# A change to a kernel

A Trainium2 kernel in Tile. Each change is traced through the code before it is run; then its result is given, and at the end why.

## The inputs

From the reference program:

~~~python
kernel_name = 'mk_sandwich_d1_jaxref_r8_993c89'
~~~

The reference program's inputs, by name, type and shape:

~~~text
L0_attn_hidden_states: float32 [32, 256, 128]
L0_attn_encoder_hidden_states: float32 [1, 256, 128]
L0_attn_scorer_logits: float32 [1, 256]
L0_attn_ln1_g: float32 [128]
L0_attn_ln1_b: float32 [128]
L0_attn_c_attn_w: float32 [128, 384]
L0_attn_c_attn_b: float32 [384]
L0_attn_attn_proj_w: float32 [128, 128]
L0_attn_attn_proj_b: float32 [128]
L0_attn_lnx_g: float32 [128]
L0_attn_lnx_b: float32 [128]
L0_attn_q_attn_w: float32 [128, 128]
L0_attn_q_attn_b: float32 [128]
L0_attn_x_kv_w: float32 [128, 256]
L0_attn_x_kv_b: float32 [256]
L0_attn_x_proj_w: float32 [128, 128]
L0_attn_x_proj_b: float32 [128]
L0_attn_ln2_g: float32 [128]
L0_attn_ln2_b: float32 [128]
L0_attn_fc_w: float32 [128, 512]
L0_attn_fc_b: float32 [512]
L0_attn_mlp_proj_w: float32 [512, 128]
L0_attn_mlp_proj_b: float32 [128]
L0_ffn_gate_w: float32 [128, 8]
L0_ffn_gate_b: float32 [8]
L0_ffn_sw1: float32 [1, 128, 256]
L0_ffn_sb1: float32 [1, 256]
L0_ffn_sw2: float32 [1, 128, 128]
L0_ffn_sb2: float32 [1, 128]
L0_ffn_rw1: float32 [8, 128, 256]
L0_ffn_rb1: float32 [8, 256]
L0_ffn_rw2: float32 [8, 128, 128]
L0_ffn_rb2: float32 [8, 128]
~~~

## The kernel

This version passes the check below. Parts that the changes do not touch are left out, as marked.

~~~python
from contextlib import ExitStack
import concourse.bass as bass
import concourse.tile as tile
from concourse import mybir
from concourse._compat import with_exitstack
from concourse.masks import make_identity
F32 = mybir.dt.float32
BF16 = mybir.dt.bfloat16
AF = mybir.ActivationFunctionType
ALU = mybir.AluOpType
AX = mybir.AxisListType
PSUM = bass.MemoryType.PSUM
P = 128
D = 128
S = 256
NH = 16
HD = 8
NG = 4
NJ = 4
FF = 512
NE = 8
EPS = 1e-5
SCALE = HD ** -0.5
NEG = -1e30
LAG = 13
V_BUFS = 4
QK_BUFS = 4
AHEAD = 8
SOON = 2
COLS = ["ln1_g", "ln1_b", "lnx_g", "lnx_b", "ln2_g", "ln2_b", "bq", "bk", "bqx", "bkx", "bv", "bvx"]
C_FC = len(COLS)
C_B1 = C_FC + FF // P
NCOL = C_B1 + 2 * (NE + 1)
R_BO, R_BOX, R_BM, R_SC = 0, D, 2 * D, 3 * D
R_GB = R_SC + S
NROW = R_GB + NE
@with_exitstack
def transformer_moe_kernel(ctx: ExitStack, tc: tile.TileContext, ins, out: bass.AP):
    nc = tc.nc
    x_in = ins["x"]
    NT = x_in.shape[0] // P
    NB = NT // 2
    const = ctx.enter_context(tc.tile_pool(name="const", bufs=1))
    h_all = const.tile([P, NT, D], F32, name="h_all")
    xv = x_in.rearrange("(n p) d -> p n d", p=P)
    cols = const.tile([P, NCOL], F32, name="cols")
    nc.scalar.dma_start(out=cols, in_=ins["cols"])
    rows = const.tile([P, NROW], F32, name="rows")
    def weight(name, shape, src, eng):
        t = const.tile(shape, F32, name=name)
        eng.dma_start(out=t, in_=src)
        return t
# ... lines 53 to 58 left out
    wqx = weight("wqx", [P, D], ins["q_attn_w"], nc.scalar)
    def col(i):
        return cols[:, i : i + 1]
    c_of = {n: col(i) for i, n in enumerate(COLS)}
    def row(at, n):
        return rows[:, at : at + n]
    ident = const.tile([P, P], F32, name="ident")
    make_identity(nc, ident)
    ident_b = const.tile([P, P], BF16, name="ident_b")
    make_identity(nc, ident_b)
    nhalf = const.tile([P, 4], F32, name="nhalf")
    nc.gpsimd.memset(nhalf, -0.5)
    strips = const.tile([P, 9 * P + 2 * 32], BF16, name="strips")
    eyes = strips[:, 0 : 9 * P].rearrange("p (a n) -> p a n", n=P)
    eye = eyes[:, 0:4, :]
    eye_q = {False: eye, True: eyes[:, 4:9, :]}
    tri_q, tri_k = strips[:, 9 * P : 9 * P + 32], strips[:, 9 * P + 32 : 9 * P + 64]
    q_spare = {cross: const.tile([HD, S], BF16, name=f"q_spare{int(cross)}") for cross in (False, True)}
    k_spare = const.tile([HD, 3, S], BF16, name="k_spare")
    parts = const.tile([1, 3, S], BF16, name="parts")
    mod32 = const.tile([P, 3 * NJ], F32, name="mod32")
    div32 = const.tile([P, 4], F32, name="div32")
    pick = const.tile([P, NJ, P], BF16, name="pick")
    def spares():
        for cross, t in q_spare.items():
            nc.gpsimd.memset(t, 0.0)
            nc.gpsimd.affine_select(out=t, in_=t, compare_op=ALU.is_ge, fill=NEG, base=2 * cross,
                                    pattern=[[1, S]], channel_multiplier=-32)
        nc.gpsimd.memset(q_spare[True][0:1], 1.0)
        nc.gpsimd.memset(k_spare, 0.0)
        first = k_spare[:, 0, :]
# ... lines 90 to 94 left out
    def diagonals():
        nc.gpsimd.memset(strips[0:32], 0.0)
        for t, n, base in ((eye, 4, 0), (eye_q[True], 5, -2)):
            nc.gpsimd.affine_select(out=t[0:32], in_=t[0:32], compare_op=ALU.not_equal, fill=1.0, base=base,
                                    pattern=[[32, n], [-1, P]], channel_multiplier=1)
        for t, m in ((tri_q, 1), (tri_k, -1)):
            nc.gpsimd.affine_select(out=t[0:32], in_=t[0:32], compare_op=ALU.is_ge, fill=NEG, base=0,
                                    pattern=[[-m, 32]], channel_multiplier=m)
        for g in range(1, NG):
            nc.sync.dma_start(out=strips[32 * g : 32 * g + 32], in_=strips[0:32])
    def logit_parts():
        left = const.tile([1, S], F32, name="left")
        nc.vector.tensor_scalar(left, rows[0:1, R_SC : R_SC + S], -3e38, None, ALU.max)
        for i in range(3):
            nc.vector.tensor_copy(parts[:, i, :], left)
            if i < 2:
                nc.vector.tensor_tensor(left, left, parts[:, i, :], ALU.subtract)
    def picks():
        nc.vector.tensor_reduce(
            mod32, ident.rearrange("p (t r) -> p r t", r=32)[:, 0 : 3 * NJ, :], AX.X, ALU.add)
        nc.vector.tensor_reduce(div32, ident.rearrange("p (t r) -> p t r", r=32), AX.X, ALU.add)
        pick_j = const.tile([P, NJ], F32, name="pick_j")
        nc.vector.tensor_reduce(pick_j, mod32.rearrange("p (t j) -> p j t", j=NJ), AX.X, ALU.add)
        nc.vector.tensor_copy(pick, pick_j.unsqueeze(2).to_broadcast([P, NJ, P]))
    bqs = const.tile([P, 2], F32, name="bqs")
# ... lines 120 to 122 left out
    def bank(name, dtype=F32, n=512):
        return rings["ps"].tile([P, n], dtype, tag="ps", name=name)
    out_bias = {cross: const.tile([P, 1, D], F32, name=f"out_bias{int(cross)}") for cross in (False, True)}
    def out_biases():
        for cross, name, w, at in ((False, "bv", wo, R_BO), (True, "bvx", wox, R_BOX)):
            wide = const.tile([P, P], F32, name=f"{name}_wide")
            nc.vector.tensor_copy(wide, c_of[name].to_broadcast([P, P]))
            pb = bank("pb")
            nc.tensor.matmul(pb[:, 0:D], lhsT=wide, rhs=w, start=True, stop=True)
            nc.vector.tensor_tensor(out_bias[cross][:, 0, :], pb[:, 0:D], row(at, D), ALU.add)
    def moments(pool, srcs, tag):
        n = len(srcs)
        st = pool.tile([P, n, 6], F32, tag=f"st{tag}", name="st")
        mv = pool.tile([P, n, 2], F32, tag=f"mv{tag}", name="mv")
        for i, s in enumerate(srcs):
            nc.vector.bn_stats(st[:, i, :], s)
            nc.vector.bn_aggr(mv[:, i, :], st[:, i, :])
        return mv
    def rsqrt(pool, mv, mul, add, tag):
        n = mv.shape[1]
        r = pool.tile([P, n], F32, tag=f"r{tag}", name="r")
        nc.gpsimd.tensor_scalar(r, mv[:, :, 1], mul, add, ALU.mult, ALU.add)
        nc.gpsimd.tensor_tensor(r, r, nhalf[:, 0:n], ALU.pow)
        return r
    def normed(dst, src, mv, r, i):
        nc.vector.tensor_scalar(dst, src, mv[:, i, 0:1], r[:, i : i + 1], ALU.subtract, ALU.mult)
    with ExitStack() as actx:
        rings["sc"] = actx.enter_context(tc.tile_pool(name="ps_sc", bufs=2, space=PSUM))
        rings["ps"] = actx.enter_context(tc.tile_pool(name="ps_a", bufs=4, space=PSUM))
        wk = actx.enter_context(tc.tile_pool(name="wk", bufs=3))
        wl = actx.enter_context(tc.tile_pool(name="wl", bufs=5))
        wtp = actx.enter_context(tc.tile_pool(name="wtp", bufs=1))
        kx = actx.enter_context(tc.tile_pool(name="kx", bufs=1))
        dram = actx.enter_context(tc.tile_pool(name="dram", bufs=1, space=bass.MemoryType.DRAM))
        def transposed(srcs, g, b, dst):
            pt = bank("pt_x")
            for i, s in enumerate(srcs):
                nc.tensor.transpose(pt[:, i * P : (i + 1) * P], s, ident)
            n = len(srcs) * P
            if g is None:
                nc.scalar.copy(dst, pt[:, 0:n])
            else:
                nc.scalar.activation(dst, pt[:, 0:n], AF.Identity, bias=b, scale=g)
        def query_rows(name):
            return dram.tile([NJ, 32, 4, S], BF16, name=name)
        def key_rows(name):
            return dram.tile([NJ, 32, 4, 3, S], BF16, name=name)
# ... lines 170 to 172 left out
        def fill_spare(d, src):
            n = len(src.shape) - 1
            if n == 1:
                to = d.rearrange("c (g d) i t -> d (c g) i t", d=HD)[:, :, 3, :]
                nc.sync.dma_start(out=to, in_=src.unsqueeze(1).to_broadcast([HD, NJ * NG, S]))
            else:
                to = d.rearrange("c (g d) i j t -> d (c g) i (j t)", d=HD)[:, :, 3, :]
                nc.sync.dma_start(out=to, in_=src.rearrange("d j t -> d (j t)").unsqueeze(1).to_broadcast([HD, NJ * NG, 3 * S]))
        def projected(*todo):
# ... lines 182 to 185 left out
            x = wk.tile([P, n, S], F32, tag="qk", name="qk", bufs=2)
            for i, (_, _, bias, scale, _) in enumerate(todo):
                nc.scalar.activation(x[:, i, :], pq[:, i * S : i * S + S], AF.Identity, bias=bias, scale=scale)
            p = wk.tile([P, n, 3, S], BF16, tag="qkp", name="qkp", bufs=2)
# ... lines 190 to 200 left out
        def load_queries(t, d):
            nc.sync.dma_start(out=t, in_=d.rearrange("c m i t -> (m i) c t"))
        def load_keys(t, d):
            nc.sync.dma_start(out=t.rearrange("p c j t -> p c (j t)"), in_=d.rearrange("c m i j t -> (m i) c (j t)"))
        qs = {cross: [kx.tile([P, NJ, S], BF16, name=f"qs{int(cross)}{i}") for i in range(QK_BUFS)]
              for cross in (False, True)}
        krs = [kx.tile([P, NJ, 3, S], BF16, name=f"kr{i}") for i in range(QK_BUFS)]
        krx = kx.tile([P, NJ, 3, S], BF16, name="krx")
        WINDOW = (0, 32, 82, 114)
        VW = 164
        def of_heads(t, n):
            return t.rearrange("p s (j x) -> p s j x", x=41)[:, :, :, 0:n]
        def values(w, xT, dst):
            pv = bank("pv")
            for t in range(2):
                nc.tensor.matmul(pv[:, t * D : (t + 1) * D], lhsT=xT[:, t * P : (t + 1) * P], rhs=w,
                                 start=True, stop=True)
            for t in range(2):
                nc.scalar.copy(of_heads(dst[:, t], HD),
                               pv[:, t * D : (t + 1) * D].rearrange("p (s j d) -> p s j d", j=NJ, d=HD))
        v_pads = [kx.tile([P, 2, NG, VW], F32, name=f"vpad{i}") for i in range(V_BUFS)]
        v_cross = kx.tile([P, 2, NG, VW], F32, name="vpadx")
        def value_frame(t):
            nc.vector.memset(t, 0.0)
            for kb in range(2):
                nc.vector.memset(of_heads(t[:, kb], HD + 1)[:, :, :, HD : HD + 1], 1.0)
        mps = {}
        for cross in (False, True):
            for qb in range(2):
                for i in range(2):
                    mps[cross, qb, i] = kx.tile([P, NG, 32], BF16, name=f"mparts{int(cross)}{qb}{i}")
        def max_frames(cross):
            for qb in range(2):
                for i in range(2):
                    nc.gpsimd.memset(mps[cross, qb, i], 0.0)
        encT = kx.tile([P, S], F32, name="encT")
        def encoder_rows():
            fill_spare(kx_rows, k_spare)
            to = kx_rows.rearrange("c (g d) i j t -> d (c g) i (j t)", d=HD)[0:1, :, 3, :]
            nc.sync.dma_start(out=to, in_=parts.rearrange("d j t -> d (j t)").unsqueeze(1).to_broadcast([1, NJ * NG, 3 * S]))
        def encoder_turned():
            transposed([enc[:, 0, :], enc[:, 1, :]], None, None, encT)
        def encoder_keys():
            projected((wkvx[:, 0:D], encT, c_of["bkx"], 1.0, kx_rows))
            load_keys(krx, kx_rows)
        def encoder_values():
            value_frame(v_cross)
            values(wkvx[:, D : 2 * D], encT, v_cross)
        held = {}
        def take(key, x):
            assert key not in held, key
            held[key] = x
        def give(key, x):
            assert held.pop(key) is x
        class Attention:
            def __init__(self, b, cross):
                self.b, self.cross = b, cross
                self.hs = [h_all[:, 2 * b + t, :] for t in range(2)]
                self.ms, self.mp, self.wts, self.avs, self.done = {}, {}, {}, {}, 0
            def load(self):
                self.x = wl.tile([P, 2, D], F32, tag="x", name="x")
                nc.sync.dma_start(out=self.x, in_=xv[:, 2 * self.b : 2 * self.b + 2, :])
            def spares(self):
                i = self.b % QK_BUFS
                fill_spare(q_rows[self.cross][i], q_spare[self.cross])
                if not self.cross:
                    fill_spare(k_rows[i], k_spare)
            def normed_in(self):
                self.xn = wk.tile([P, 2, D], F32, tag="xn", name="xn")
                if self.cross:
                    mv = moments(wk, self.hs, "a")
                    r = rsqrt(wk, mv, 1.0, EPS, "a")
                    for t in range(2):
                        normed(self.xn[:, t, :], self.hs[t], mv, r, t)
                else:
                    xs = [self.x[:, t, :] for t in range(2)]
                    mv = moments(wk, xs, "a")
                    r1 = rsqrt(wk, mv, 1.0, EPS, "a")
                    r2 = rsqrt(wk, mv, 1.0 + EPS, EPS * EPS, "b")
                    for t in range(2):
                        normed(self.xn[:, t, :], xs[t], mv, r2, t)
                        nc.gpsimd.tensor_scalar(self.hs[t], xs[t], mv[:, t, 0:1], r1[:, t : t + 1],
                                                ALU.subtract, ALU.mult)
            def biased(self):
                h = h_all[:, 2 * self.b : 2 * self.b + 2, :]
                nc.gpsimd.tensor_tensor(h, h, out_bias[self.cross].to_broadcast([P, 2, D]), ALU.add)
            def turned(self):
                self.xT = wk.tile([P, S], F32, tag="xT", name="xT")
                n = "lnx" if self.cross else "ln1"
                transposed([self.xn[:, 0, :], self.xn[:, 1, :]], c_of[n + "_g"], c_of[n + "_b"], self.xT)
            def projections(self):
                i = self.b % QK_BUFS
# ... lines 293 to 306 left out
            def values(self):
                take(("v", self.b % V_BUFS), self)
                self.vp = v_pads[self.b % V_BUFS]
                if self.b < V_BUFS:
                    value_frame(self.vp)
                values(wqkv[:, 2 * D : 3 * D], self.xT, self.vp)
            def query_halves(self):
                out = []
                for qb in range(2):
                    n = 4 if qb == 0 and not self.cross else 2
                    out += [(qb, range(j, j + n), gp) for j in range(0, NJ, n) for gp in range(2)]
                return out
            def maxima(self, qb, js, gp):
                nk = S if qb else (P + 2 if self.cross else P)
                n = len(js)
                if qb not in self.ms:
                    self.ms[qb] = wl.tile([P, NG, NJ], F32, tag="m", name="m")
                m = self.ms[qb]
                work = {}
                t4 = rings["sc"].tile([P, 2, 512], F32, tag="sc", name="sc")[:, :, 0 : n * nk].rearrange(
                    "p g (c k) -> p g c k", k=nk)
                for g in (2 * gp, 2 * gp + 1):
                    st = slice(32 * g, 32 * g + 32)
                    t3 = t4[:, g % 2]
                    todo = [(nk, t3[:, c, :], self.qs[st, j, qb * P : qb * P + P], self.kr[st, j, part, 0:nk],
# ... lines 332 to 338 left out
                def after():
                    nc.vector.tensor_reduce(m[:, 2 * gp : 2 * gp + 2, js[0] : js[0] + n], t4, AX.X, ALU.max, negate=True)
                return work, after
            def split(self, qb):
                m = self.ms[qb]
                mp = self.mp[qb] = mps[self.cross, qb, self.b % 2]
                r = wk.tile([P, NG, NJ], F32, tag="mr", name="mr")
                for i in range(3):
                    p = mp[:, :, NJ * i : NJ * i + NJ]
                    nc.gpsimd.tensor_copy(p, m if i == 0 else r)
                    if i < 2:
                        nc.gpsimd.tensor_tensor(r, m if i == 0 else r, p, ALU.subtract)
            def turned_maxima(self, qb):
                if qb == 0:
                    self.mT = wl.tile([P, S], BF16, tag="mT", name="mT")
                pt = bank("pt_m", BF16, P)
                nc.tensor.transpose(pt, self.mp[qb].rearrange("p g r -> p (g r)"), ident_b)
                nc.scalar.copy(self.mT[:, qb * P : qb * P + P], pt)
            def key_halves(self):
                out = []
                for kb in range(2):
                    n = 4 if kb and not self.cross else 2
                    out += [(kb, range(j, j + n), gp) for j in range(0, NJ, n) for gp in range(2)]
                return out
            def queries(self, kb):
                q0 = 0 if kb == 0 else (P - 2 if self.cross else P)
                return q0, S - q0
            def weights(self, kb, js, gp):
# ... lines 367 to 387 left out
                def after():
                    for g, t in tiles:
                        cols, bufs = (512, 18) if n * nq > 260 else (260, 8)
                        w = wtp.tile([P, cols], F32, tag=f"wt{cols}", name="wt", bufs=bufs)
                        nc.scalar.activation(w[:, 0 : n * nq], t, AF.Exp)
                        for c, j in enumerate(js):
                            self.wts[kb, g, j] = w[:, c * nq : (c + 1) * nq]
                    self.done += 1
                    if self.done == len(self.key_halves()):
                        give(("qs", self.cross, self.b % QK_BUFS), self)
                        if not self.cross:
                            give(("kr", self.b % QK_BUFS), self)
                return work, after
            def weighted(self, qb):
# ... lines 402 to 414 left out
                avs = self.avs[qb] = wk.tile([P, 2, P], F32, tag="avs", name="avs", bufs=6)
# ... lines 416 to 420 left out
            def back(self):
# ... lines 422 to 425 left out
                rec = wk.tile([P, 2, 2, NG, 2], F32, tag="rec", name="rec")
                self.a = wk.tile([P, 2, NG, NJ, HD], F32, tag="a", name="a")
# ... lines 428 to 433 left out
            def turned_back(self):
                pt = bank("pt_a")
                for t in range(2):
                    nc.tensor.transpose(pt[:, t * P : t * P + P],
                                        self.a[:, t].rearrange("p s j d -> p (s j d)"), ident)
                self.aT = wk.tile([P, S], F32, tag="aT", name="aT")
                nc.scalar.copy(self.aT, pt[:, 0:S])
            def joined(self):
                po = bank("po")
                for t in range(2):
                    nc.tensor.matmul(po[:, t * D : t * D + D], lhsT=self.aT[:, t * P : t * P + P],
                                     rhs=wox if self.cross else wo, start=True, stop=True)
                nc.vector.tensor_tensor(h_all[:, 2 * self.b : 2 * self.b + 2, :],
                                        po[:, 0 : 2 * D].rearrange("p (t d) -> p t d", t=2),
                                        h_all[:, 2 * self.b : 2 * self.b + 2, :], ALU.add)
        def issue(*works):
# ... lines 450 to 454 left out
            while todo:
                g = min(todo, key=lambda g: done[g])
                cost, dst, lhsT, rhs, start = todo[g].pop(0)
                done[g] += cost + 8
                nc.tensor.matmul(dst, lhsT=lhsT, rhs=rhs, start=start, stop=False, skip_group_check=True)
                if not todo[g]:
                    del todo[g]
        pairs = [(Attention(b, False), Attention(b, True)) for b in range(NB)]
        def planned(taken):
            extra, filled, by_query, by_key, first, joined, free = {}, {}, {}, {}, {}, {}, {}
            def on(step, f, *args):
                extra.setdefault(step, []).append((f, args))
            def full(step, cost, f, *args, reach=10):
                def price(e):
                    return max(0, filled.get(e, 0) + cost - 2.3) + 0.5 * (e in taken) + 0.02 * (e - step)
                e = min(range(step + step % 2, max(step + step % 2, step + reach) + 1, 2), key=price)
                filled[e] = filled.get(e, 0) + cost
                on(e, f, *args)
                return e
            def columns(step, f, *args):
                e = step + step % 2
                own.add(e)
                on(e, f, *args)
                return e
            own = set()
            at = begun = ended = 0
            cross = True
            while ended < NB:
                ready = ended < begun and first[ended] <= at
                cross = begun == NB or (ready and not cross) or begun - ended == AHEAD
                if cross:
                    x = pairs[ended][1]
                    at = max(at, first[ended])
                    ended += 1
                else:
                    x = pairs[begun][0]
                    begun += 1
                qk, v = (x.cross, "qk", x.b % QK_BUFS), (x.cross, "v", x.b % V_BUFS)
                at = max(at, free.get(qk, -99) + 10)
                at += at % 2
                halves, keys = x.query_halves(), x.key_halves()
                s = at
                at += len(halves)
                if not x.cross:
                    on(s - 28, x.load)
                lead = min(24, s - joined[x.b] - 2) if x.cross else 24
                on(s - lead, x.normed_in)
                if x.b < QK_BUFS:
                    on(s - 23, x.spares)
                on(s + 2, x.biased)
                e = max(s - lead + 4, free.get(qk, -99) - 2)
                e = full(e, 0.5, x.turned, reach=s - 10 - e)
                e = max(e + 2, free.get(qk, -99))
                e = full(e, 0.6 if x.cross else 1.1, x.projections, reach=s - 8 - e)
                assert e <= s - 8, (e, s)
                if not x.cross:
                    full(max(e + 2, free.get(v, -99)), 0.55, x.values)
                for i, h in enumerate(halves):
                    by_query[s + i] = (x, h)
                for qb in range(2):
                    last = s + max(i for i, h in enumerate(halves) if h[0] == qb)
                    on(last + 1, x.split, qb)
                    e = full(last + 3, 0.13, x.turned_maxima, qb, reach=s + LAG - last - 4)
                    assert e < s + LAG
                for i, h in enumerate(keys):
                    by_key[s + LAG + i] = (x, h)
                end = s + LAG + len(keys)
                free[qk] = end + 1
                half = end if x.cross else s + LAG + sum(h[0] == 0 for h in keys)
                e = columns(half + 1, x.weighted, 0)
                e = columns(max(e + 2, end + 1), x.weighted, 1)
                free[v] = e + 2
                e = full(e + 2, 0.5, x.back)
                e = full(e + 2, 0.25, x.turned_back)
                e = full(e + 2, 0.6, x.joined)
                joined[x.b] = e
                first[x.b] = e + (26 if x.b >= SOON else 16)
            on(-24, spares)
            on(-21, diagonals)
            on(-19, max_frames, False)
            on(-17, picks)
            on(-15, out_biases)
            full(-5, 0.5, encoder_turned, reach=2)
            on(-5, logit_parts)
            on(-4, encoder_rows)
            full(-2, 0.4, encoder_keys, reach=2)
            full(0, 0.4, encoder_values)
            on(2, max_frames, True)
            return extra, by_query, by_key, own
        own = set()
        for _ in range(4):
            extra, by_query, by_key, own = planned(own)
        with tc.manual_schedule(engines={mybir.EngineType.PE}):
            s = min(extra) // 2 * 2 - 1
            while s <= max(extra):
                works = []
                for t in (s, s + 1):
                    works += [x.maxima(*h) for x, h in [by_query[t]]] if t in by_query else []
                    works += [x.weights(*h) for x, h in [by_key[t]]] if t in by_key else []
                issue(*[w for w, _ in works])
                for _, after in works:
# ... lines 556 to 560 left out
    rings["ps"] = ctx.enter_context(tc.tile_pool(name="ps", bufs=8, space=PSUM))
    late = ctx.enter_context(tc.tile_pool(name="late", bufs=1))
    x_all = late.tile([P, NT, D], F32, name="x_all")
    wfc = late.tile([P, FF], F32, name="wfc")
    nc.sync.dma_start(out=wfc, in_=ins["fc_w"])
    wmlp = late.tile([P, FF // P, D], F32, name="wmlp")
    nc.sync.dma_start(out=wmlp, in_=ins["mlp_proj_w"].rearrange("(c p) d -> p c d", p=P))
    wgate = late.tile([P, NE], F32, name="wgate")
    nc.sync.dma_start(out=wgate, in_=ins["gate_w"])
    for i in range(0, NT, 8):
        nc.sync.dma_start(out=x_all[:, i : i + 8, :], in_=xv[:, i : i + 8, :])
    w1 = late.tile([P, NE + 1, 2 * D], F32, name="w1")
    w2 = late.tile([P, NE + 1, D], F32, name="w2")
    nc.sync.dma_start(out=w1[:, 0:NE, :], in_=ins["rw1"].rearrange("e d f -> d e f"))
    nc.sync.dma_start(out=w1[:, NE, :], in_=ins["sw1"])
    nc.sync.dma_start(out=w2[:, 0:NE, :], in_=ins["rw2"].rearrange("e f d -> f e d"))
    nc.sync.dma_start(out=w2[:, NE, :], in_=ins["sw2"])
    xnT = h_all.rearrange("p n d -> p (n d)")
    lg = late.tile([P, NT, NE], F32, name="lg")
    CH = 4
    NCH = NT // CH
    cwp = late.tile([P, NT, 32], BF16, name="cwp")
    nc.gpsimd.memset(cwp, 0.0)
    nc.gpsimd.memset(cwp[:, :, 3 * NE : 3 * NE + 1], 1.0)
    rank = late.tile([P, NE], F32, name="rank")
    for e in range(NE):
        nc.gpsimd.memset(rank[:, e : e + 1], float(NE - e))
    sel_e = late.tile([P, NE], F32, name="sel_e")
    nc.vector.tensor_reduce(
        sel_e, ident.rearrange("p (t r) -> p r t", r=32)[:, 0:NE, :], AX.X, ALU.add)
    for i in range(1, 3):
        more = late.tile([P, NE], F32, name=f"sel_{i}")
        nc.vector.tensor_reduce(
            more, ident.rearrange("p (t r) -> p r t", r=32)[:, NE * i : NE * i + NE, :], AX.X, ALU.add)
        nc.vector.tensor_tensor(sel_e, sel_e, more, ALU.add)
    sel = late.tile([P, NE, P], BF16, name="sel")
    nc.vector.tensor_copy(sel, sel_e.unsqueeze(2).to_broadcast([P, NE, P]))
    bias2 = late.tile([P, D], F32, name="bias2")
    nc.gpsimd.memset(bias2, 0.0)
    for t in range(4):
        for i in range(3):
            at = 32 * t + NE * i
            nc.sync.dma_start(out=bias2[at : at + NE, :], in_=ins["rb2"])
        nc.sync.dma_start(out=bias2[32 * t + 3 * NE : 32 * t + 3 * NE + 1, :], in_=ins["sb2"])
    bias3 = late.tile([P, 3, D], BF16, name="bias3")
    def in_parts(eng, dst, src):
        for i in range(3):
            eng.tensor_copy(dst[i], src)
            if i < 2:
                eng.tensor_tensor(src, src, dst[i], ALU.subtract)
    in_parts(nc.gpsimd, [bias3[:, i, :] for i in range(3)], bias2)
    GC = 4
    def choose(pool, k):
        n = GC * CH
        t0 = k * n
        def big_t(name):
            return pool.tile([P, n, NE], F32, tag=name, name=name)
        def small_t(name):
            return pool.tile([P, n], F32, tag=name, name=name)
        def bc(a):
            return a.unsqueeze(2).to_broadcast([P, n, NE])
        rank_b = rank.unsqueeze(1).to_broadcast([P, n, NE])
        def first_of(src, mx, name):
            at = big_t(f"at{name}")
            nc.vector.tensor_tensor(at, src, bc(mx), ALU.is_equal)
            nc.vector.tensor_tensor(at, at, rank_b, ALU.mult)
            top = small_t(f"top{name}")
            nc.vector.tensor_reduce(top, at, AX.X, ALU.max)
            one = big_t(f"one{name}")
            nc.vector.tensor_tensor(one, at, bc(top), ALU.is_equal)
            return one
        l = lg[:, t0 : t0 + n, :]
        mx1 = small_t("mx1")
        nc.vector.tensor_reduce(mx1, l, AX.X, ALU.max)
        pr = big_t("pr")
        nc.vector.tensor_tensor(pr, l, bc(mx1), ALU.subtract)
        nc.scalar.activation(pr, pr, AF.Exp)
        yield
        den = small_t("den")
        nc.vector.tensor_reduce(den, pr, AX.X, ALU.add)
        nc.vector.reciprocal(den, den)
        nc.vector.tensor_tensor(pr, pr, bc(den), ALU.mult)
        yield
        one1 = first_of(l, mx1, "1")
        yield
        rest = big_t("rest")
        nc.vector.scalar_tensor_tensor(rest, one1, NEG, l, ALU.mult, ALU.add)
        mx2 = small_t("mx2")
        nc.vector.tensor_reduce(mx2, rest, AX.X, ALU.max)
        yield
        one2 = first_of(rest, mx2, "2")
        nc.vector.tensor_tensor(one1, one1, one2, ALU.add)
        nc.vector.tensor_tensor(pr, pr, one1, ALU.mult)
        yield
        in_parts(nc.vector, [cwp[:, t0 : t0 + n, NE * i : NE * i + NE] for i in range(3)], pr)
    ch_ = ctx.enter_context(tc.tile_pool(name="choose", bufs=1))
    with ExitStack() as mctx:
        wk = mctx.enter_context(tc.tile_pool(name="wkm", bufs=3))
        gp_ = mctx.enter_context(tc.tile_pool(name="gelu", bufs=3))
        def shift(mv, r, tag):
            s = wk.tile([P, CH], F32, tag=f"s{tag}", name="s")
            nc.gpsimd.tensor_tensor(s, mv[:, :, 0], r, ALU.mult)
            nc.gpsimd.tensor_scalar(s, s, -1.0, None, ALU.mult)
            return s
        def tiles_of(t):
            return [t[:, i, :] for i in range(CH)]
        class Chunk:
            def __init__(self, c):
                self.c = c
                self.sl = slice(c * CH, c * CH + CH)
                self.hs = h_all[:, self.sl, :]
                self.xs = x_all[:, self.sl, :]
            def wide(self, name, bufs):
                return wk.tile([P, CH, D], F32, tag=name, name=name, bufs=bufs)
            def stats_in(self):
                mv = moments(wk, tiles_of(self.hs), "a")
                self.r = rsqrt(wk, mv, 1.0, EPS, "a")
                self.s = shift(mv, self.r, "a")
                self.xn = self.wide("xn", 2)
            def norm_in(self, i):
                nc.scalar.activation(self.xn[:, i, :], self.hs[:, i, :], AF.Identity,
                                     bias=self.s[:, i : i + 1], scale=self.r[:, i : i + 1])
            def residual(self):
                self.h3 = self.wide("h3", 6)
                nc.gpsimd.tensor_tensor(self.h3, self.hs, row(R_BM, D).unsqueeze(1).to_broadcast([P, CH, D]), ALU.add)
            def turned(self):
                pt = bank("pt")
                for i in range(CH):
                    nc.tensor.transpose(pt[:, i * P : (i + 1) * P], self.xn[:, i, :], ident)
                self.xT = wk.tile([P, CH * P], F32, tag="xT", name="xT")
                nc.scalar.activation(self.xT, pt, AF.Identity, bias=c_of["ln2_b"], scale=c_of["ln2_g"])
            def up(self, f):
                if f == 0:
                    self.g = gp_.tile([P, FF // P, CH * P], F32, tag="g", name="g")
                pf = bank("pf")
                nc.tensor.matmul(pf, lhsT=wfc[:, f * P : (f + 1) * P], rhs=self.xT, start=True, stop=True)
                nc.scalar.activation(self.g[:, f, :], pf, AF.Gelu_apprx_tanh, bias=col(C_FC + f))
            def down(self):
                po = bank("po").rearrange("p (i d) -> p i d", d=D)
                for i in range(CH):
                    for f in range(FF // P):
                        nc.tensor.matmul(po[:, i, :], lhsT=self.g[:, f, i * P : (i + 1) * P], rhs=wmlp[:, f, :],
                                         start=f == 0, stop=f == FF // P - 1)
                nc.vector.tensor_tensor(self.h3, po, self.h3, ALU.add)
                mv = moments(wk, tiles_of(self.h3), "b")
                self.r = rsqrt(wk, mv, 1.0, EPS, "b")
                self.s = shift(mv, self.r, "b")
            def norm_out(self, i):
                nc.scalar.activation(self.h3[:, i, :], self.h3[:, i, :], AF.Identity,
                                     bias=self.s[:, i : i + 1], scale=self.r[:, i : i + 1])
            def add(self):
                nc.gpsimd.tensor_tensor(self.xs, self.xs, self.h3, ALU.add)
            def stats_again(self):
                self.mv = moments(wk, tiles_of(self.xs), "c")
                self.r = rsqrt(wk, self.mv, 1.0, EPS, "c")
            def norm_again(self):
                self.xm = self.wide("xm", 2)
                for i in range(CH):
                    normed(self.xm[:, i, :], self.xs[:, i, :], self.mv, self.r, i)
            def turned_again(self):
                pt = bank("pt")
                for i in range(CH):
                    nc.tensor.transpose(pt[:, i * P : (i + 1) * P], self.xm[:, i, :], ident)
                nc.scalar.copy(xnT[:, self.c * CH * P : (self.c + 1) * CH * P], pt)
            def gate(self):
                pg = bank("pg")[:, 0 : CH * NE].rearrange("p (i e) -> p i e", e=NE)
                for i in range(CH):
                    t = self.c * CH + i
                    nc.tensor.matmul(pg[:, i, :], lhsT=xnT[:, t * P : (t + 1) * P], rhs=wgate, start=True, stop=True)
                nc.vector.tensor_tensor(
                    lg[:, self.sl, :], pg, row(R_GB, NE).unsqueeze(1).to_broadcast([P, CH, NE]), ALU.add)
        pieces = [(7, "norm_again"), (0, "stats_in")]
        for f in range(FF // P):
            pieces += [(3, "up", f), (1, "norm_in", f)]
        pieces += [(1, "residual"), (2, "turned"), (6, "stats_again"), (7, "turned_again")]
        pieces += [(5, "norm_out", i) for i in range(CH)]
        pieces += [(5, "add"), (4, "down"), (8, "gate")]
        chunks = [Chunk(c) for c in range(NCH)]
        chosen = [choose(ch_, k) for k in range(NCH // GC)]
        E = mybir.EngineType
        with tc.manual_schedule(engines={E.PE, E.Activation, E.DVE, E.Pool}):
            for s in range(NCH + 8):
                for at, piece, *args in pieces:
                    if 0 <= s - at < NCH:
                        getattr(chunks[s - at], piece)(*args)
                if s >= GC + 8:
                    next(chosen[0], None)
    hp = ctx.enter_context(tc.tile_pool(name="hp", bufs=2))
    wk = ctx.enter_context(tc.tile_pool(name="wke", bufs=3))
    ov = out.rearrange("(n p) d -> p n d", p=P)
    def experts(c):
        rhs = xnT[:, c * CH * P : (c + 1) * CH * P]
        pw = bank("pw", BF16, P)
        nc.tensor.transpose(pw, cwp[:, c * CH : (c + 1) * CH, :].rearrange("p t r -> p (t r)"), ident_b)
        cwd = wk.tile([P, CH, P], BF16, tag="cwd", name="cwd")
        nc.vector.tensor_tensor(
            cwd, pw.unsqueeze(1).to_broadcast([P, CH, P]),
            div32.unsqueeze(2).to_broadcast([P, CH, P]), ALU.mult)
        h = hp.tile([P, NE + 1, CH * P], F32, tag="h", name="h")
        for e in range(NE + 1):
            pa = bank("pa")
            pb = bank("pb")
            nc.tensor.matmul(pa, lhsT=w1[:, e, 0:D], rhs=rhs, start=True, stop=True)
            nc.tensor.matmul(pb, lhsT=w1[:, e, D : 2 * D], rhs=rhs, start=True, stop=True)
            sa = wk.tile([P, CH * P], F32, tag="sa", name="sa")
            nc.scalar.activation(sa, pa, AF.Silu, bias=col(C_B1 + 2 * e))
            nc.vector.scalar_tensor_tensor(h[:, e, :], pb, col(C_B1 + 2 * e + 1), sa, ALU.add, ALU.mult)
            if e < NE:
                pc = bank("pc")
                nc.tensor.matmul(pc, lhsT=sel[:, e, :], rhs=cwd.rearrange("p t q -> p (t q)"),
                                 start=True, stop=True)
                nc.vector.tensor_tensor(h[:, e, :], h[:, e, :], pc, ALU.mult)
        yield
        po = bank("po").rearrange("p (i d) -> p i d", d=D)
        for i in range(CH):
            for e in range(NE + 1):
                nc.tensor.matmul(po[:, i, :], lhsT=h[:, e, i * P : (i + 1) * P], rhs=w2[:, e, :],
                                 start=e == 0, stop=False)
            for j in range(3):
                nc.tensor.matmul(po[:, i, :], lhsT=cwd[:, i, :], rhs=bias3[:, j, :], start=False, stop=j == 2)
        mv = moments(wk, [po[:, i, :] for i in range(CH)], "d")
        r = rsqrt(wk, mv, 1.0, EPS, "d")
        y = wk.tile([P, CH, D], F32, tag="y", name="y")
        for i in range(CH):
            normed(y[:, i, :], po[:, i, :], mv, r, i)
        nc.gpsimd.tensor_tensor(y, y, x_all[:, c * CH : (c + 1) * CH, :], ALU.add)
        nc.sync.dma_start(out=ov[:, c * CH : (c + 1) * CH, :], in_=y)
    for _ in chosen[0]:
        pass
    running, c = [], 0
    while c < NCH or running:
        if c < NCH:
            if c % GC == 1 and c // GC + 1 < NCH // GC:
                for _ in chosen[c // GC + 1]:
                    pass
            running.append(experts(c))
            c += 1
        running = [s for s in running if next(s, "end") != "end"]
def kernel(**inputs):
    import numpy as np
    import concourse.bacc as bacc
    from concourse.bass_utils import run_bass_kernel_spmd
    a = {k.replace("L0_attn_", "").replace("L0_ffn_", ""): np.asarray(v) for k, v in inputs.items()}
    shape = a["hidden_states"].shape
    def halves(b):
        return [b[..., i : i + P].reshape(-1, P) for i in range(0, b.shape[-1], P)]
    turn = np.arange(D).reshape(NG, NJ, HD).transpose(1, 0, 2).reshape(-1)
    turn_w = {"c_attn": 2, "q_attn": 1, "x_kv": 1}
    for n, k in turn_w.items():
        order = np.concatenate([i * D + turn for i in range(k)] + [np.arange(k * D, a[n + "_b"].shape[-1])])
        a[n + "_w"], a[n + "_b"] = a[n + "_w"][:, order], a[n + "_b"][order]
    qkv_b, kvx_b = halves(a["c_attn_b"]), halves(a["x_kv_b"])
    named = {n: a[n].reshape(1, P) for n in COLS if n in a}
    named |= {"bq": qkv_b[0], "bk": qkv_b[1], "bqx": a["q_attn_b"].reshape(1, P), "bkx": kvx_b[0], "bv": qkv_b[2], "bvx": kvx_b[1]}
    packed = [named[n] for n in COLS] + halves(a["fc_b"])
    b1 = np.concatenate([a["rb1"], a["sb1"]])
    packed.append(b1.reshape(2 * (NE + 1), P))
    rows = [a["attn_proj_b"], a["x_proj_b"], a["mlp_proj_b"], a["scorer_logits"], a["gate_b"]]
    given = {
        "x": a["hidden_states"].reshape(-1, D),
        "enc": a["encoder_hidden_states"].reshape(-1, D),
        "cols": np.concatenate(packed).T,
        "rows": np.concatenate([r.reshape(-1) for r in rows]),
        "sw1": a["sw1"][0],
        "sw2": a["sw2"][0],
        "sb2": a["sb2"],
    }
    for n in ("c_attn_w", "attn_proj_w", "q_attn_w", "x_kv_w", "x_proj_w", "fc_w", "mlp_proj_w", "gate_w",
              "rw1", "rw2", "rb2"):
        given[n] = a[n]
    nc = bacc.Bacc("TRN2", target_bir_lowering=False, num_devices=1)
    arrays, ins = {}, {}
    for name, v in given.items():
        v = np.ascontiguousarray(v)
        arrays[f"in_{name}_dram"] = v
        ins[name] = nc.dram_tensor(f"in_{name}_dram", v.shape, mybir.dt.from_np(v.dtype), kind="ExternalInput").ap()
    o = nc.dram_tensor("out_dram", given["x"].shape, F32, kind="ExternalOutput").ap()
    with tile.TileContext(nc) as tc:
        transformer_moe_kernel(tc, ins, o)
    r = run_bass_kernel_spmd(nc, [arrays], core_ids=[0])
    return r.results[0]["out_dram"].reshape(shape)
~~~

## The check

Each version is built for the chip and then run in the instruction-level simulator with its race detector on. The run must end, and the outputs must be finite and agree with the reference within bounds. A version can fail by a data race, a semaphore race, a deadlock, NaN or inf, wrong values, a read of memory that it has not written, or a refusal by the build. The simulator fills memory that was never written with NaN and refuses most reads of bytes that still belong to an earlier tile. Tile gives a tile its slot at its first write; tiles of one tag take their slots in the order in which the code first writes them, while other ready work may be reordered; a deadlock over slots is found when the kernel is built.

## Change 1, to the kernel above

~~~diff
--- before.py
+++ after.py
@@ -22,7 +22,7 @@
 EPS = 1e-5
 SCALE = HD ** -0.5
 NEG = -1e30
-LAG = 13
+LAG = 15
 V_BUFS = 4
 QK_BUFS = 4
 AHEAD = 8
@@ -68,6 +68,9 @@
     make_identity(nc, ident_b)
     nhalf = const.tile([P, 4], F32, name="nhalf")
     nc.gpsimd.memset(nhalf, -0.5)
+    phalf = const.tile([P, 2, 2], F32, name="halves")
+    nc.gpsimd.memset(phalf[:, 0, :], 0.5)
+    nc.gpsimd.memset(phalf[:, 1, :], -0.5)
     strips = const.tile([P, 9 * P + 2 * 32], BF16, name="strips")
     eyes = strips[:, 0 : 9 * P].rearrange("p (a n) -> p a n", n=P)
     eye = eyes[:, 0:4, :]
@@ -275,15 +278,20 @@
                 else:
                     xs = [self.x[:, t, :] for t in range(2)]
                     mv = moments(wk, xs, "a")
-                    r1 = rsqrt(wk, mv, 1.0, EPS, "a")
-                    r2 = rsqrt(wk, mv, 1.0 + EPS, EPS * EPS, "b")
+                    r = wk.tile([P, 2, 2], F32, tag="rab", name="r")
+                    ratio, r2 = r[:, 0, :], r[:, 1, :]
+                    nc.vector.tensor_scalar(r2, mv[:, :, 1], 1.0 + EPS, EPS * EPS, ALU.mult, ALU.add)
+                    nc.vector.tensor_scalar(ratio, mv[:, :, 1], 1.0, EPS, ALU.mult, ALU.add)
+                    nc.vector.reciprocal(ratio, ratio)
+                    nc.vector.tensor_tensor(ratio, ratio, r2, ALU.mult)
+                    nc.gpsimd.tensor_tensor(r, r, phalf, ALU.pow)
                     for t in range(2):
                         normed(self.xn[:, t, :], xs[t], mv, r2, t)
-                        nc.gpsimd.tensor_scalar(self.hs[t], xs[t], mv[:, t, 0:1], r1[:, t : t + 1],
-                                                ALU.subtract, ALU.mult)
+                        nc.vector.scalar_tensor_tensor(self.hs[t], self.xn[:, t, :], ratio[:, t : t + 1],
+                                                       out_bias[False][:, 0, :], ALU.mult, ALU.add)
             def biased(self):
                 h = h_all[:, 2 * self.b : 2 * self.b + 2, :]
-                nc.gpsimd.tensor_tensor(h, h, out_bias[self.cross].to_broadcast([P, 2, D]), ALU.add)
+                nc.gpsimd.tensor_tensor(h, h, out_bias[True].to_broadcast([P, 2, D]), ALU.add)
             def turned(self):
                 self.xT = wk.tile([P, S], F32, tag="xT", name="xT")
                 n = "lnx" if self.cross else "ln1"
@@ -501,7 +509,8 @@
                 on(s - lead, x.normed_in)
                 if x.b < QK_BUFS:
                     on(s - 23, x.spares)
-                on(s + 2, x.biased)
+                if x.cross:
+                    on(s + 2, x.biased)
                 e = max(s - lead + 4, free.get(qk, -99) - 2)
                 e = full(e, 0.5, x.turned, reach=s - 10 - e)
                 e = max(e + 2, free.get(qk, -99))
@@ -514,7 +523,7 @@
                 for qb in range(2):
                     last = s + max(i for i, h in enumerate(halves) if h[0] == qb)
                     on(last + 1, x.split, qb)
-                    e = full(last + 3, 0.13, x.turned_maxima, qb, reach=s + LAG - last - 4)
+                    e = full(last + 4, 0.13, x.turned_maxima, qb, reach=s + LAG - 3 - last - 4)
                     assert e < s + LAG
                 for i, h in enumerate(keys):
                     by_key[s + LAG + i] = (x, h)
@@ -531,15 +540,15 @@
                 first[x.b] = e + (26 if x.b >= SOON else 16)
             on(-24, spares)
             on(-21, diagonals)
-            on(-19, max_frames, False)
+            on(-3, max_frames, False)
             on(-17, picks)
-            on(-15, out_biases)
+            on(-26, out_biases)
             full(-5, 0.5, encoder_turned, reach=2)
             on(-5, logit_parts)
             on(-4, encoder_rows)
             full(-2, 0.4, encoder_keys, reach=2)
             full(0, 0.4, encoder_values)
-            on(2, max_frames, True)
+            on(8, max_frames, True)
             return extra, by_query, by_key, own
         own = set()
         for _ in range(4):
@@ -585,16 +594,6 @@
     rank = late.tile([P, NE], F32, name="rank")
     for e in range(NE):
         nc.gpsimd.memset(rank[:, e : e + 1], float(NE - e))
-    sel_e = late.tile([P, NE], F32, name="sel_e")
-    nc.vector.tensor_reduce(
-        sel_e, ident.rearrange("p (t r) -> p r t", r=32)[:, 0:NE, :], AX.X, ALU.add)
-    for i in range(1, 3):
-        more = late.tile([P, NE], F32, name=f"sel_{i}")
-        nc.vector.tensor_reduce(
-            more, ident.rearrange("p (t r) -> p r t", r=32)[:, NE * i : NE * i + NE, :], AX.X, ALU.add)
-        nc.vector.tensor_tensor(sel_e, sel_e, more, ALU.add)
-    sel = late.tile([P, NE, P], BF16, name="sel")
-    nc.vector.tensor_copy(sel, sel_e.unsqueeze(2).to_broadcast([P, NE, P]))
     bias2 = late.tile([P, D], F32, name="bias2")
     nc.gpsimd.memset(bias2, 0.0)
     for t in range(4):
@@ -651,6 +650,7 @@
         one2 = first_of(rest, mx2, "2")
         nc.vector.tensor_tensor(one1, one1, one2, ALU.add)
         nc.vector.tensor_tensor(pr, pr, one1, ALU.mult)
+        nc.vector.tensor_copy(lg[:, t0 : t0 + n, :], pr)
         yield
         in_parts(nc.vector, [cwp[:, t0 : t0 + n, NE * i : NE * i + NE] for i in range(3)], pr)
     ch_ = ctx.enter_context(tc.tile_pool(name="choose", bufs=1))
@@ -745,57 +745,82 @@
                         getattr(chunks[s - at], piece)(*args)
                 if s >= GC + 8:
                     next(chosen[0], None)
-    hp = ctx.enter_context(tc.tile_pool(name="hp", bufs=2))
+    hp = ctx.enter_context(tc.tile_pool(name="hp", bufs=4))
     wk = ctx.enter_context(tc.tile_pool(name="wke", bufs=3))
     ov = out.rearrange("(n p) d -> p n d", p=P)
-    def experts(c):
-        rhs = xnT[:, c * CH * P : (c + 1) * CH * P]
-        pw = bank("pw", BF16, P)
-        nc.tensor.transpose(pw, cwp[:, c * CH : (c + 1) * CH, :].rearrange("p t r -> p (t r)"), ident_b)
-        cwd = wk.tile([P, CH, P], BF16, tag="cwd", name="cwd")
-        nc.vector.tensor_tensor(
-            cwd, pw.unsqueeze(1).to_broadcast([P, CH, P]),
-            div32.unsqueeze(2).to_broadcast([P, CH, P]), ALU.mult)
-        h = hp.tile([P, NE + 1, CH * P], F32, tag="h", name="h")
-        for e in range(NE + 1):
-            pa = bank("pa")
-            pb = bank("pb")
+    ON_ACT = (2, 4, 6)
+    class Experts:
+        def __init__(self, c):
+            self.c, self.h = c, {}
+            self.tiles = range(c * CH, c * CH + CH)
+        def spread(self):
+            pw = bank("pw", BF16, P)
+            nc.tensor.transpose(pw, cwp[:, self.c * CH : (self.c + 1) * CH, :].rearrange("p t r -> p (t r)"), ident_b)
+            self.cwd = wk.tile([P, CH, P], BF16, tag="cwd", name="cwd")
+            nc.vector.tensor_tensor(
+                self.cwd, pw.unsqueeze(1).to_broadcast([P, CH, P]),
+                div32.unsqueeze(2).to_broadcast([P, CH, P]), ALU.mult)
+        def up(self, e):
+            rhs = xnT[:, self.c * CH * P : (self.c + 1) * CH * P]
+            pa, pb = bank("pa"), bank("pb")
             nc.tensor.matmul(pa, lhsT=w1[:, e, 0:D], rhs=rhs, start=True, stop=True)
             nc.tensor.matmul(pb, lhsT=w1[:, e, D : 2 * D], rhs=rhs, start=True, stop=True)
             sa = wk.tile([P, CH * P], F32, tag="sa", name="sa")
             nc.scalar.activation(sa, pa, AF.Silu, bias=col(C_B1 + 2 * e))
-            nc.vector.scalar_tensor_tensor(h[:, e, :], pb, col(C_B1 + 2 * e + 1), sa, ALU.add, ALU.mult)
-            if e < NE:
-                pc = bank("pc")
-                nc.tensor.matmul(pc, lhsT=sel[:, e, :], rhs=cwd.rearrange("p t q -> p (t q)"),
-                                 start=True, stop=True)
-                nc.vector.tensor_tensor(h[:, e, :], h[:, e, :], pc, ALU.mult)
-        yield
-        po = bank("po").rearrange("p (i d) -> p i d", d=D)
-        for i in range(CH):
-            for e in range(NE + 1):
-                nc.tensor.matmul(po[:, i, :], lhsT=h[:, e, i * P : (i + 1) * P], rhs=w2[:, e, :],
-                                 start=e == 0, stop=False)
-            for j in range(3):
-                nc.tensor.matmul(po[:, i, :], lhsT=cwd[:, i, :], rhs=bias3[:, j, :], start=False, stop=j == 2)
-        mv = moments(wk, [po[:, i, :] for i in range(CH)], "d")
-        r = rsqrt(wk, mv, 1.0, EPS, "d")
-        y = wk.tile([P, CH, D], F32, tag="y", name="y")
-        for i in range(CH):
-            normed(y[:, i, :], po[:, i, :], mv, r, i)
-        nc.gpsimd.tensor_tensor(y, y, x_all[:, c * CH : (c + 1) * CH, :], ALU.add)
-        nc.sync.dma_start(out=ov[:, c * CH : (c + 1) * CH, :], in_=y)
+            h = self.h[e] = hp.tile([P, CH * P], F32, tag="h", name="h")
+            nc.vector.scalar_tensor_tensor(h, pb, col(C_B1 + 2 * e + 1), sa, ALU.add, ALU.mult)
+        def down(self, e):
+            h = self.h.pop(e)
+            po = bank("po").rearrange("p (i d) -> p i d", d=D)
+            for i in range(CH):
+                nc.tensor.matmul(po[:, i, :], lhsT=h[:, i * P : (i + 1) * P], rhs=w2[:, e, :], start=True, stop=e < NE)
+                if e == NE:
+                    for j in range(3):
+                        nc.tensor.matmul(po[:, i, :], lhsT=self.cwd[:, i, :], rhs=bias3[:, j, :], start=False, stop=j == 2)
+            if e == NE:
+                self.y = wk.tile([P, CH, D], F32, tag="y", name="y", bufs=2)
+                nc.scalar.copy(self.y, po)
+            elif e in ON_ACT:
+                z = wk.tile([P, CH, D], F32, tag="z", name="z", bufs=4)
+                for i, t in enumerate(self.tiles):
+                    nc.scalar.activation(z[:, i, :], po[:, i, :], AF.Copy, scale=lg[:, t, e : e + 1])
+                if e == ON_ACT[0]:
+                    self.z = z
+                else:
+                    nc.gpsimd.tensor_tensor(self.z, self.z, z, ALU.add)
+            else:
+                for i, t in enumerate(self.tiles):
+                    nc.vector.scalar_tensor_tensor(self.y[:, i, :], po[:, i, :], lg[:, t, e : e + 1], self.y[:, i, :],
+                                                   ALU.mult, ALU.add)
+        def end(self):
+            nc.vector.tensor_tensor(self.y, self.y, self.z, ALU.add)
+            mv = moments(wk, [self.y[:, i, :] for i in range(CH)], "d")
+            r = rsqrt(wk, mv, 1.0, EPS, "d")
+            for i in range(CH):
+                normed(self.y[:, i, :], self.y[:, i, :], mv, r, i)
+            sl = slice(self.c * CH, (self.c + 1) * CH)
+            nc.gpsimd.tensor_tensor(self.y, self.y, x_all[:, sl, :], ALU.add)
+            nc.sync.dma_start(out=ov[:, sl, :], in_=self.y)
     for _ in chosen[0]:
         pass
-    running, c = [], 0
-    while c < NCH or running:
-        if c < NCH:
-            if c % GC == 1 and c // GC + 1 < NCH // GC:
-                for _ in chosen[c // GC + 1]:
-                    pass
-            running.append(experts(c))
-            c += 1
-        running = [s for s in running if next(s, "end") != "end"]
+    order = [NE] + list(range(NE))
+    ways = [(x, e) for x in map(Experts, range(NCH)) for e in order]
+    LATE = 2
+    with tc.manual_schedule(engines={mybir.EngineType.PE}):
+        for k in range(len(ways) + LATE):
+            if k < len(ways):
+                x, e = ways[k]
+                if e == NE:
+                    if x.c % GC == 1 and x.c // GC + 1 < NCH // GC:
+                        for _ in chosen[x.c // GC + 1]:
+                            pass
+                    x.spread()
+                x.up(e)
+            if k >= LATE:
+                x, e = ways[k - LATE]
+                x.down(e)
+                if e == order[-1]:
+                    x.end()
 def kernel(**inputs):
     import numpy as np
     import concourse.bacc as bacc
~~~

### Trace

1. Hunks, in order.
 - `LAG` 13→15: every weights step moves two later relative to its scores.
 - `phalf` [P,2,2] F32, name "halves", two Pool memsets (0.5, -0.5).
 - Self branch of `normed_in`: tile `r`, tag "rab"; ratio and r2 on DVE, one Pool `pow`; `self.hs` now made from `self.xn` plus `out_bias[False]`.
 - `biased`: always `out_bias[True]`, only scheduled for cross.
 - `turned_maxima` start and reach altered.
 - `max_frames(False)` -19→-3, `out_biases` -15→-26, `max_frames(True)` 2→8.
 - `sel_e`, `more`, `sel` removed.
 - `choose`: `pr` copied into `lg[:, t0:t0+n, :]`.
 - Expert phase: class `Experts`; `h` [P,512] tag "h" with 4 slots, `y` 2, `z` 4, `po` per expert; PE order manual.

2. LAG: keys and collisions. Starts `s` are even (`at += at % 2`). Self has halves 2+4=6 and keys 4+2=6; cross has 8 and 8. Keys occupy s+15..s+20 or s+15..s+22. Since the next attention starts at least 6 or 8 later, and it has the same lag, `by_key` gets no duplicate index. Parity is also kept, because 13 and 15 are both odd and pairs begin odd.

3. Does `turned_maxima` land before the weights that read `mT`? Self qb 0: last=s+1, call step s+5, reach 7, candidates s+6..s+12. Self qb 1: last=s+5, step s+9, reach 3, candidates s+10, s+12. Cross qb 0: last=s+3, step s+7, reach 5, s+8..s+12. Cross qb 1: last=s+7, step s+11, reach 1, only s+12. All are below s+15, and `assert e < s + LAG` holds.

4. Can `split` of b+2 overwrite `mps[cross, qb, b%2]` before b's transpose? Self b+2 starts at s+12 at the earliest, so its splits are at s+14 (qb 0) and s+18 (qb 1). The last transposes of b are at s+12. Cross b+2 starts at s+16 or later. Code order is right, and Tile tracks the WAR.

5. Ring lifetimes under the longer lag. `mT` has 5 slots and lives about s+6 to s+22; with a new one every 6 steps three or four are live. `qs`/`kr`: `free[qk] = end + 1` carries the new LAG, and `at >= free + 10` pushes s. With e=free-2=s-12, `turned` is at most s-10 and `projections` at most s-8, so that assert holds. The `wt` tiles live from weights to `weighted`, which moved together. Tag 260: 8 tiles per cross; last read at end+3, next cross's first such tile at end+4 or later. Tag 512: self keeps 12 tiles, its kb 0 half used at s+20 and s+22, and 4 more arrive at s+21/22, so 16 of 18. `weights`, `weighted` and `projections` are partly left out; their bodies are not altered.

6. `values`: it starts from the later of `free[v]`, about s'+24 for b-4, and e+2, at most s-6, and the reach is 10, so with s ≥ s'+32 it is at most s+4, while its first `weighted` is at s+20. No late write.

7. Arithmetic of `normed_in`. r2 raw = var(1+EPS)+EPS², ratio raw = r2raw/(var+EPS). `pow` with `phalf[:,0]`=0.5 on `r[:,0]` and -0.5 on `r[:,1]` gives ratio = sqrt(r2raw/(var+EPS)) and r2 = r2raw^-0.5. Then xn·ratio = (x-mean)·(var+EPS)^-0.5, the old r1 result. The DVE order writes r2 raw before ratio reads it; all bytes of `r` are written before Pool reads. DVE→Pool→DVE edges cross engines and Tile puts the semaphores. All operands are SBUF starting at partition 0, so the Trainium skill's VectorE warning on inputs starting in different quadrants does not apply.

8. Who writes `out_bias[False]` before its first read? First self s=0: `load` at -28, `normed_in` at -24. `out_biases` at -26 precedes it in code. It needs `rows`, `wo`, `wox`, `cols`; `wox`'s and `rows`' loads lie in left-out lines, ahead of the loop or used by the same function before. The loop begins at min(extra)//2*2-1 = -29, so step -26 is visited. PE merely waits on the weight DMA there.

9. Is the bias added exactly once? Self: in `hs`, before `joined`. Cross: `normed_in` reads `h_all` at ≥ joined+2 (lead ≤ s-joined-2), `biased` at s+2 adds `out_bias[True]` after that read, `joined` later. Old code added the self bias at s+2 before `joined` too, so the cross LN sees the same sum.

10. Frames. `max_frames(False)` at -3 precedes the first self split at 2. For cross, first[0] is e+16 with e beyond s+24, so its first split is past 40; 8 precedes it. `encoder_*` steps did not move.

11. `lg` reuse. `l` is read by mx1, pr, `first_of` and `rest`, all ahead of the copy, which comes after `pr *= one1` and before `in_parts` spoils `pr`. `gate` for chunks 0–3 ends at s=11 and `chosen[0]` starts at s=12. Later gates write other slices. For c≥4, `chosen[1]`, `chosen[2]` and `chosen[3]` run in full at c=1, 5 and 9, ahead of reads.

12. Expert order: NE,0..7. `down(NE)` makes `y` by `scalar.copy` before e=0 adds to it. e=2 creates `self.z`; 4 and 6 add on Pool; 0,1,3,5,7 go to `y`; `end` sums both. Eight weighted experts plus shared, each once. Biases: three `cwd`×`bias3` matmuls at e==NE, including `sb2` through the 1.0 column. Equivalent to the former weighted `h`.

13. PSUM flags: each i group in `po` runs start=True to its end before the next i starts. As the Trainium skill's PSUM page says, the next start clears bits only, not data, so finished columns survive. `stop=e < NE` leaves the NE group open until j==2. `lhsT=h[:, i*P:...]` F32 with F32 `w2`; BF16 pair for bias, as separate matmuls.

14. Slots, could they cycle? `h`(k) reuses `h`(k-4), whose `down` is in iteration k-2. `z` number 4 (chunk 1, e=4, k=14) needs one free slot, and chunk 0's three `z` tiles all have their last use earlier: those of e=4 and e=6 in the Pool adds of iterations 7 and 9, `self.z` in `end` in iteration 10. `y` of chunk c+2 needs `end` of c, earlier. `ps` has 8 banks, about 3 per trip, each read in the same trip by ACT or DVE. Every needed release precedes its claimant in code, so fixed PE order closes no cycle.

15. Legality and space. Pool touches `z`, `y`, `x_all`, `r`: SBUF only. DVE `scalar_tensor_tensor` has one PSUM input. ACT `Copy` with a [P,1] scale: the Trainium skill's ScalarE page allows a per-partition scale, bias stays immediate. Space: hp falls from 36864 to 8192 bytes, `z` adds 8192, and `sel` goes; the attention phase gains only `phalf` and a tiny "rab". No name is left that reads `sel`.

16. Weighing: no fault follows from any step. The riskiest new access is the `out_bias[False]` read at step -24, closed by `on(-26, out_biases)`; next is `lg` doubling as weights, closed by the copy standing before `in_parts`. The remaining doubt is the unseen lines and the builder's handling of `Copy` with a pointer scale. The forecast is that the version passes.

Verdict before the run: it passes the check (chance of passing: 86 in 100).

### Result

The version passed the check. It also gave the right result on a Trainium2 chip.

## Why change 1 passed

A near version read memory that it had not written, or went out of bounds:

~~~text
RuntimeError: Attempt to read data for sbuf tensor out_bias0_101 (id: 28) accessed memory that's uninitialized
~~~

From that version to this one:

~~~diff
--- before.py
+++ after.py
@@ -543,5 +543,5 @@
             on(-3, max_frames, False)
             on(-17, picks)
-            on(-23, out_biases)
+            on(-26, out_biases)
             full(-5, 0.5, encoder_turned, reach=2)
             on(-5, logit_parts)
~~~

`normed_in` for the self branch now reads `out_bias[False][:, 0, :]` when it forms `self.hs`. Before the change it did not read that tile; `biased` did, at `on(s + 2, x.biased)`, and `out_biases` at -15 was early enough. The first self attention has s = 0, and `on(s - lead, x.normed_in)` with `lead` 24 puts the new read at -24. The planner runs its steps in ascending order, so the writer must be traced first. `on(-26, out_biases)` does this: the loop goes through the pair -27/-26 before -25/-24. Tile then sees a write followed by a read and orders the two.

The near version had `on(-23, out_biases)`. Its step falls in the pair -23/-22, after the read at -24. The code order therefore held a read with no earlier write, and no dependency could make the reader wait. The message names `out_bias0_101`, which is the tile built as `f"out_bias{int(cross)}"` with `cross` False; the reader is likely the `scalar_tensor_tensor` in `normed_in`, since the message does not name an instruction. The rule comes from the code's step order and the check's refusal of unwritten memory, which the message shows.

The trace in hindsight. The forecast was right. Step 8 decided it: it set the writer at -26 against the first read at -24, and the near run confirms that this margin matters. Recounting gives the same values for the `turned_maxima` windows, the tag 260 and 512 tiles, the `h`, `z` and `y` slots, and the 36864 and 8192 byte sums. Step 5 leaned on left-out `weights` and `weighted`, and step 8 on left-out weight loads. The result settles those doubts for this kernel, and also that `AF.Copy` with a per-partition scale is accepted and gives right values, on the chip as well.

To carry over. When a Tile kernel's hand-made step plan gains an earlier reader of a tile, compare the first reader's step with the writer's step, since a write traced after the read cannot order it.
